# A change to a kernel

A Trainium2 kernel in raw Bass. Each change is traced through the code before it is run; then its result is given, and at the end why.

## The inputs

From the reference program:

~~~python
kernel_name = 'mk_lm_tower_d1_tok_ids768_r4_19dda6'
~~~

The reference program's inputs, by name, type and shape:

~~~text
x: int32 [8, 256]
L0_tok_embed_table: float32 [12565, 64]
L0_tok_proj_up: float32 [192, 64]
L0_attn_Wq: float32 [192, 192]
L0_attn_bq: float32 [192]
L0_attn_Wk: float32 [192, 192]
L0_attn_bk: float32 [192]
L0_attn_Wv: float32 [192, 192]
L0_attn_bv: float32 [192]
L0_ffn_Wg: float32 [192, 4]
L0_ffn_bg: float32 [4]
L0_ffn_We: float32 [4, 192, 4]
L0_ffn_be: float32 [4, 4]
L0_ffn_W1: float32 [4, 4, 192, 768]
L0_ffn_b1: float32 [4, 4, 768]
L0_ffn_W2: float32 [4, 4, 768, 192]
L0_ffn_b2: float32 [4, 4, 192]
L0_ffn_Wp: float32 [192, 192]
L0_ffn_bp: float32 [192]
L0_ffn_gamma: float32 [192]
L0_ffn_beta: float32 [192]
~~~

## The kernel

This version passes the check below. Parts that the changes do not touch are left out, as marked.

~~~python
from contextlib import ExitStack
import numpy as np
import concourse.bass as bass
from concourse import mybir
F32 = mybir.dt.float32
F16 = mybir.dt.float16
BF16 = mybir.dt.bfloat16
I32 = mybir.dt.int32
U32 = mybir.dt.uint32
ALU = mybir.AluOpType
ACT = mybir.ActivationFunctionType
AX = mybir.AxisListType
P = 128
EPS = 1e-5
def at_least(eng, sem, count):
    if isinstance(count, int) and count <= 0:
        return
    eng.wait_ge(sem, count)
def lm_tower(nc, x, table, proj, Wq, bq, Wk, bk, Wv, bv, Wg, bg, We, be, W1, b1, W2, b2, Wp, bp, gamma, beta, out):
    B, S = x.shape
    VOCAB, RANK = table.shape
    D = proj.shape[0]
    G, E = We.shape[0], We.shape[2]
    H = W1.shape[3]
    NT = B * S // P
    TOKENS = NT * P
    CB = S // P
    DR = D - P
    D1 = D + 1
    R1 = RANK + 1
    DL = D + 4 * (1 + G)
    EX = G * E
    K = 2
    HC = H // P
    C = 1 + G
    SLOTS = 4
    ROUNDS = -(-(K * TOKENS // P + EX - 1) // SLOTS)
    ST = ROUNDS * SLOTS
    STP = ST + 2 * SLOTS
    GROUP = 8
    LOAD1, LOAD2 = 48, 16
    DG = D // DR
    BUSY = 9
    LATE = 3
    EARLY = (B - LATE) * CB
    FULL = K * TOKENS // P // SLOTS
    AHEAD = (FULL + 1) * SLOTS - 1
    assert (CB, RANK, K) == (2, 64, 2) and HC * P == H and S == CB * P
    ROW = 2 * D
    HB = HC // 2
    x_rows = nc.dram_tensor("x_rows", [TOKENS, ROW], F32).ap()
    y_rows = nc.dram_tensor("y_rows", [K * TOKENS + SLOTS * P, D], F32).ap()
    with ExitStack() as ctx:
        def sb(name, shape, dt=F32):
            return ctx.enter_context(nc.sbuf_tensor(name, shape, dt))
        def sem(name):
            return ctx.enter_context(nc.semaphore(name))
        diff = sb("diff", [P, P])
        ident = sb("ident", [P, P])
        before = sb("before", [P, P], BF16)
        ones = sb("ones", [P, P], BF16)
        lane = sb("lane", [P, P], F16)
        rank4 = sb("rank4", [P, G])
        step_i = sb("step_i", [P, 3], I32)
        step_f = sb("step_f", [P, 2])
        later = sb("later", [P, SLOTS - 1])
        fill = sb("fill", [P, SLOTS - 1])
        carry = sb("carry", [P, EX, NT])
        row_id = sb("row_id", [P, K, NT])
        dump = sb("dump", [P, ROUNDS, SLOTS])
        ids = sb("ids", [P, NT], I32)
        proj_s = sb("proj_s", [D // 2, 2, 2, RANK])
        projT = sb("projT", [P, D])
        PcT = sb("PcT", [P, CB, D])
        PT = sb("PT", [P, CB, DL])
        Pc = sb("Pc", [D // 2, 2, RANK])
        pmean = sb("pmean", [P, 8])
        mean_w = sb("mean_w", [D // 2, D // 2])
        vkq = sb("vkq", [D // 2, 3, 2, D1])
        vkqT = sb("vkqT", [D // 2, 3, 2, D])
        vkqc = sb("vkqc", [D // 2, 3, 2, R1])
        M1T = sb("M1T", [P, R1])
        M2 = sb("M2", [P, DL])
        gates = sb("gates", [D // 2, 2, C, 4])
        gates_c = sb("gates_c", [D // 2, 2, 4 * C])
        gate_b = sb("gate_b", [P, C, 4])
        Wp_m = sb("Wp_m", [P, D])
        Wp_r = sb("Wp_r", [DR + EX + 1, D])
        b2_s = sb("b2_s", [EX, D])
        b2T_m = sb("b2T_m", [P, EX])
        b2T_r = sb("b2T_r", [DR, EX])
        b2p = sb("b2p", [EX, D])
        gam = sb("gam", [P, D])
        bet = sb("bet", [P, D])
        emb = sb("emb", [P, NT, RANK])
        lowT = sb("lowT", [P, B, P])
        h2 = sb("h2", [P, NT, D])
        lh = sb("lh", [P, 2, CB, R1])
        lT = sb("lT", [P, 2, CB * P])
        gram = sb("gram", [P, 2, R1])
        gv = sb("gv", [P, 2, DL])
        bb = sb("bb", [P, 2, DL])
        x2 = sb("x2", [P, NT, D])
        raw = sb("raw", [P, NT, 4 * C])
        mu2, rs2 = sb("mu2", [P, NT]), sb("rs2", [P, NT])
        stats = sb("stats", [P, 2, CB, 6])
        mv = sb("mv", [P, 3 + LATE, CB, 2])
        ve = sb("ve", [P, 3 + LATE, CB])
        sd = sb("sd", [P, 3 + LATE, CB])
        rs = sb("rs", [P, 3 + LATE, CB])
        tn = sb("tn", [P, 3 + LATE, CB])
        lg = sb("lg", [P, NT * C, 4])
        runs_known, steps_known, pos_step = (sem(n) for n in ("runs_known", "steps_known", "pos_step"))
        rows_done = sem("rows_done")
        hot_own, hot_row = sem("hot_own"), sem("hot_row")
        experts_counted, experts_mm, tokens_known = (sem(n) for n in (
            "experts_counted", "experts_mm", "tokens_known"))
        lx = sb("lx", [P, NT * C, 4])
        r4 = sb("r4", [P, NT * C])
        pr = sb("pr", [P, NT, C, 4])
        pmax = sb("pmax", [P, NT, C])
        first = sb("first", [P, NT, C, 4])
        pr_v, first_v = (a[:, :, :, :].rearrange("p i c e -> p (i c) e") for a in (pr, first))
        pmax_v = pmax[:, :, :].rearrange("p i c -> p (i c)")
        key = sb("key", [P, NT * C, 4])
        kmax = sb("kmax", [P, NT * C])
        pg2 = sb("pg2", [P, NT, G])
        second = sb("second", [P, NT, G])
        gmax2 = sb("gmax2", [P, NT])
        sel = sb("sel", [P, K, NT, EX])
        both = sb("both", [P, NT, EX], BF16)
        wg_ = sb("wg_", [P, NT, G])
        wk = sb("wk", [P, K, NT])
        upto = sb("upto", [P, EX, NT])
        count_i = sb("count_i", [P, 2, EX], I32)
        tiles_e = sb("tiles_e", [P, EX])
        end_e = sb("end_e", [P, EX])
        unit = sb("unit", [P, EX])
        base_e = sb("base_e", [P, EX])
        run_i = sb("run_i", [P, 2, SLOTS - 1], I32)
        run = sb("run", [P, SLOTS - 1])
        run_end = sb("run_end", [P, SLOTS - 1])
        run_step = sb("run_step", [P, SLOTS - 1])
        skipped = sb("skipped", [P, SLOTS - 1])
        tile_of = sb("tile_of", [P, 1])
        beyond = sb("beyond", [P, SLOTS - 1, K * NT])
        moved = sb("moved", [P, K * NT])
        slot_h = sb("slot_h", [P, K * NT], F16)
        step_h = sb("step_h", [P, K * NT], F16)
        rows_h = sb("rows_h", [P, K * NT], F16)
        past = sb("past", [P, EX])
        expert_f = sb("expert_f", [P, 1])
        expert = sb("expert", [1, STP], I32)
        tiles_used = sb("tiles_used", [1, 1], I32)
        steps_loaded = sb("steps_loaded", [1, 1], I32)
        place = sb("place", [P, NT, EX])
        placed = sb("placed", [P, K, NT, EX])
        slot_f = sb("slot_f", [P, K * NT])
        slot_i = sb("slot_i", [P, K * NT], I32)
        slot_t = sb("slot_t", [P, 2, K * NT], I32)
        slot_p = sb("slot_p", [P, 2, K * NT])
        inv = sb("inv", [P, 4, ST])
        token_of = sb("token_of", [P, STP], I32)
        dest_of = sb("dest_of", [P, ST], I32)
        mixw = sb("mixw", [P, NT, D + EX + 1])
        wsel = sb("wsel", [P, NT, EX])
        xg = [sb(f"xg{u}", [P, ROW]) for u in range(SLOTS)]
        xs = [sb(f"xs{u}", [P, DG, P]) for u in range(2)]
        W1_s = [sb(f"W1_s{u}", [P, DG, H // 2]) for u in range(SLOTS)]
        b1_s = [sb(f"b1_s{u}", [P, HC]) for u in range(SLOTS)]
        W2_s = [sb(f"W2_s{u}", [P, HC, D]) for u in range(SLOTS)]
        hT = [sb(f"hT{u}", [P, H]) for u in range(2)]
        yo = [sb(f"yo{u}", [P, D]) for u in range(SLOTS)]
        ys = sb("ys", [P, K, NT, D])
        room = ys[:, 0, :, :].rearrange("p i d -> p (i d)").bitcast(F16)
        hot_lane = room[:, 0:K * NT * P].rearrange("p (m l) -> p m l", l=P)
        hot_tile = room[:, K * NT * P:K * NT * (P + ST)].rearrange("p (m t) -> p m t", t=ST)
        stats_w = sb("stats_w", [P, 2, 8])
        ss3, ve3, sd3_s, rs3, tn3 = (sb(n, [P, NT]) for n in ("ss3", "ve3", "sd3_s", "rs3", "tn3"))
        mixT_m = sb("mixT_m", [P, 2, P])
        mixT_r = sb("mixT_r", [DR + EX + 1, 2, P])
        idle = sb("idle", [P, 8])
        warm = sb("warm", [P, P])
        fin = ys[:, 0, :, :]
        pA = [ctx.enter_context(nc.psum_tensor(f"pA{u}", [P, 1024], F32)) for u in range(2)]
        pX = [ctx.enter_context(nc.psum_tensor(f"pX{u}", [P, 512], F32)) for u in range(2)]
        pY = [ctx.enter_context(nc.psum_tensor(f"pY{u}", [P, 512], F32)) for u in range(2)]
        def units(v, j):
            return pA[v][:, 512 * (j // HB) + j % HB * P:512 * (j // HB) + (j % HB + 1) * P]
        ps_low = pX[1][:, 0:P]
        ps_hc = pA[0][:, 512:512 + CB * D].rearrange("p (c d) -> p c d", c=CB)
        ps_lT = pA[1][0:R1, 0:CB * P]
        ps_g = pX[0][0:R1, 0:R1]
        ps_v = pX[0][0:R1, P:P + DL]
        ps_b = pY[0][0:R1, 0:DL]
        ps_o = pY[1][:, 0:CB * DL].rearrange("p (c d) -> p c d", c=CB)
        ps_pr = pA[1][:, 0:D]
        ps_mean = pA[1][0:D // 2, 512:512 + RANK]
        ps_w = [ps[0:D // 2, 0:2 * D].rearrange("p (b n) -> p b n", b=2) for ps in (pX[0], pY[0], pY[1])]
        ps_m2 = pY[1][0:RANK, 0:D]
        ps_vkqc = pY[0][0:D // 2, 0:6 * RANK].rearrange("p (m a r) -> p m a r", m=3, a=2)
        ps_gmean = pA[1][0:D // 2, 512 + P:512 + P + 4 * C]
        ps_M2g, ps_PTg = pA[1][0:R1, 512 + 2 * P:512 + 2 * P + 4 * C], pA[1][:, 512 + 3 * P:512 + 3 * P + 4 * C]
        ps_m1 = pY[1][0:R1, 0:R1]
        ps_2m, ps_2r = pY[0][:, D:D + EX], pY[0][0:DR, D + EX:D + 2 * EX]
        ps_2p = pY[1][0:EX, 0:D]
        ps_rank = pX[0][:, 0:NT * EX].rearrange("p (i e) -> p i e", e=EX)
        ps_tot = pX[1][:, 0:NT * EX].rearrange("p (e i) -> p e i", e=EX)
        ps_inv = pY[0][:, 0:ST]
        ps_expert_row = pY[1][0:1, 0:P]
        ps_experts = pY[1][0:1, 0:STP]
        def ps_y(i):
            banks = [pY[0], pY[1], pA[0][:, 0:512], pA[0][:, 512:1024], pA[1][:, 0:512], pA[1][:, 512:1024]]
            return banks[i // 2 % 6][:, i % 2 * D:(i % 2 + 1) * D]
        GROUPS = [(0, 4), (4, 8), (8, 12), (12, 14), (14, 16)]
        ROOT_AT = {hi + 4: (g, lo, hi) for g, (lo, hi) in enumerate(GROUPS)}
        ids_in = sem("ids_in")
        gathered = [sem(f"gathered{b}") for b in range(B)]
        proj_in, vkq_in, gate_in, tail_in, b2_in, b2p_in = (sem(n) for n in (
            "proj_in", "vkq_in", "gate_in", "tail_in", "b2_in", "b2p_in"))
        consts, idle_set, warm_set = sem("consts"), sem("idle_set"), sem("warm_set")
        dve_done = sem("dve_done")
        masks = sem("masks")
        zeros, PT_done = sem("zeros"), sem("PT_done")
        projT_mm, projT_ev, mean_mm, PcT_done, Pc_done = (sem(n) for n in (
            "projT_mm", "projT_ev", "mean_mm", "PcT_done", "Pc_done"))
        vkqT_mm, vkqT_ev, M2_mm, M2_ev, kq_mm, kq_ev, M1_mm, M1_ev, kq_bias = (sem(n) for n in (
            "vkqT_mm", "vkqT_ev", "M2_mm", "M2_ev", "kq_mm", "kq_ev", "M1_mm", "M1_ev", "kq_bias"))
        b2T_mm, b2T_ev, b2p_mm, b2p_ev = (sem(n) for n in ("b2T_mm", "b2T_ev", "b2p_mm", "b2p_ev"))
        low_mm, low_ev = sem("low_mm"), sem("low_ev")
        h_mm, h_read, l_done = sem("h_mm"), sem("h_read"), sem("l_done")
        var12, sd12 = sem("var12"), sem("sd12")
        lT_mm, lT_ev = sem("lT_mm"), sem("lT_ev")
        gram_mm, gram_ev = sem("gram_mm"), sem("gram_ev")
        gv_mm, gv_ev = sem("gv_mm"), sem("gv_ev")
        bb_mm, bb_ev = sem("bb_mm"), sem("bb_ev")
        att_mm, h2_ev, x2_done = sem("att_mm"), sem("h2_ev"), sem("x2_done")
        x2_out = sem("x2_out")
        norm2 = sem("norm2")
        gate_b_in, gmean_mm, gates_done, gates_mm = (sem(n) for n in ("gate_b_in", "gmean_mm", "gates_done", "gates_mm"))
        lg_ready, lg_exp = sem("lg_ready"), sem("lg_exp")
        picked, counted = sem("picked"), sem("counted")
        hot, inv_mm, routed, pool_done, slots_known, ends_known, experts_known, proj_twice = (sem(n) for n in (
            "hot", "inv_mm", "routed", "pool_done", "slots_known", "ends_known", "experts_known", "proj_twice"))
        resid = sem("resid")
        pool_passed = sem("pool_passed")
        tok_in = [sem(f"tok_in{u}") for u in range(SLOTS)]
        w1_in = [sem(f"w1_in{u}") for u in range(SLOTS)]
        w2_in = [sem(f"w2_in{u}") for u in range(SLOTS)]
        sent = [sem(f"sent{u}") for u in range(SLOTS)]
        xs_mm, xs_ev, up_mm, gelu_done, down_mm, y_ev = (sem(n) for n in (
            "xs_mm", "xs_ev", "up_mm", "gelu_done", "down_mm", "y_ev"))
        moe_done, y_half, pe_passed = sem("moe_done"), sem("y_half"), sem("pe_passed")
        ys_in = [sem(f"ys_in{b}") for b in range(B)]
        y1w, mix_done, mixT_mm, mixT_ev, proj_mm, fin_done, fin_out = (sem(n) for n in (
            "y1w", "mix_done", "mixT_mm", "mixT_ev", "proj_mm", "fin_done", "fin_out"))
        var3, sd3, squared, z_done, centred = (sem(n) for n in ("var3", "sd3", "squared", "z_done", "centred"))
        W1_e = W1.rearrange("g e d h -> (g e) d h")
        b1_e = b1.rearrange("g e h -> (g e) h")
        W2_e = W2.rearrange("g e (j p) d -> (g e) p j d", p=P)
        x_store = x_rows.rearrange("(p i) d -> p i d", i=NT)
        y_load = y_rows[0:K * TOKENS, :].rearrange("(k p i) d -> k p i d", k=K, i=NT)
        out_b = out.rearrange("b (p c) d -> b p c d", c=CB)
        STEPS = B + 3
        def stage(s, off):
            return 0 <= s - off < B
        def norms(s):
            return slice(0, 2 if stage(s, 3) else 1) if s < B else slice(3, 3 + LATE)
        def tiles_in_use(eng):
            eng.wait_ge(experts_known, 1)
            return eng.value_load(tiles_used[0:1, 0:1], min_val=FULL * SLOTS, max_val=ST)
        block = ctx.enter_context(nc.Block())
        @block.sync
        def _(sp):
            with nc.allow_non_contiguous_dma(reason="small weights and ids"):
                sp.dma_start(ids[:, :].rearrange("p (b c) -> p b c", c=CB),
                             x.rearrange("b (p c) -> p b c", c=CB)).then_inc(ids_in, 16)
                sp.dma_start(proj_s[:, :, 0, :], proj.rearrange("(p a) r -> p a r", a=2)).then_inc(proj_in, 16)
                for n, (w, b) in enumerate(((Wv, bv), (Wk, bk), (Wq, bq))):
                    sp.dma_start(vkq[:, n, :, 0:D], w.rearrange("(p a) d -> p a d", a=2)).then_inc(vkq_in, 16)
                for n, b in enumerate((bv, bk, bq)):
                    sp.dma_start(vkq[:, n, :, D:D1], b.rearrange("(p a o) -> p a o", a=2, o=1)).then_inc(vkq_in, 16)
                sp.wait_ge(zeros, 1)
                sp.dma_start(M2[RANK:R1, 0:D], bv.rearrange("(a d) -> a d", a=1)).then_inc(vkq_in, 16)
                we = We.rearrange("g d e -> d g e")
                sp.dma_start(gates[:, :, 0, :], Wg.rearrange("(p a) e -> p a e", a=2)).then_inc(gate_in, 16)
                for a in range(2):
                    sp.dma_start(gates[:, a, 1:C, :], we.rearrange("(p a) g e -> a p g e", a=2)[a]).then_inc(gate_in, 16)
                sp.dma_start(gate_b[:, 0, :], bg.partition_broadcast(P)).then_inc(gate_b_in, 16)
                sp.dma_start(gate_b[:, 1:C, :], be.partition_broadcast(P)).then_inc(gate_b_in, 16)
                sp.dma_start(b2_s[:, :], b2.rearrange("g e d -> (g e) d")).then_inc(b2_in, 16)
                sp.dma_start(Wp_m[:, :], Wp[0:P, :]).then_inc(b2_in, 16)
                sp.dma_start(Wp_r[0:DR, :], Wp[P:D, :]).then_inc(b2_in, 16)
                sp.dma_start(Wp_r[DR + EX:DR + EX + 1, :], bp.rearrange("(a d) -> a d", a=1)).then_inc(tail_in, 16)
                sp.dma_start(gam[:, :], gamma.partition_broadcast(P)).then_inc(tail_in, 16)
                sp.dma_start(bet[:, :], beta.partition_broadcast(P)).then_inc(tail_in, 16)
            for b in range(B):
                sp.wait_ge(x2_done, b + 1)
                rows = slice(CB * b, CB * b + CB)
                for twin in range(2):
                    sp.dma_start(x_store[:, rows, :].rearrange("p i (g n f) -> p i g n f", g=DG, n=2)[:, :, :, twin, :],
                                 x2[:, rows, :].rearrange("p i (g f) -> p i g f", g=DG)).then_inc(x2_out, 16)
            sp.wait_ge(b2p_ev, 1)
            sp.dma_start(Wp_r[DR:DR + EX, :], b2p[:, :]).then_inc(b2p_in, 16)
            sp.wait_ge(experts_known, 1)
            sp.wait_ge(runs_known, 1)
            def load(t, u):
                e = sp.value_load(expert[0:1, bass.ds(t, 1)], min_val=0, max_val=EX - 1)
                for n in range(2):
                    sp.dma_start(W1_s[u][n * DR:(n + 1) * DR, :, :], W1_e[bass.ds(e, 1), :, n * H // 2:(n + 1) * H // 2].rearrange(
                        "a (g f) h -> (a f) g h", g=DG)).then_inc(w1_in[u], 16)
                with nc.allow_non_contiguous_dma(reason="one expert's bias in columns"):
                    sp.dma_start(b1_s[u][:, :], b1_e[bass.ds(e, 1), :].rearrange("a (j p) -> p (a j)", p=P)).then_inc(w1_in[u], 16)
                sp.dma_start(W2_s[u][:, :, :], W2_e[bass.ds(e, 1)].rearrange("a p j d -> (a p) j d")).then_inc(w2_in[u], 16)
            for t in range(SLOTS):
                if t == SLOTS - 2:
                    sp.wait_ge(pool_passed, 2)
                load(t, t)
            def renew(t, v):
                new = sp.value_load(expert[0:1, bass.ds(t, 1)], min_val=0, max_val=EX - 1)
                old = sp.value_load(expert[0:1, bass.ds(t - SLOTS, 1)], min_val=0, max_val=EX - 1)
                with sp.If(new != old):
                    load(t, v)
                with sp.Else():
                    sp.sem_inc(w1_in[v], LOAD1)
                    sp.sem_inc(w2_in[v], LOAD2)
            def body(t, u):
                sp.wait_ge(down_mm, t)
                renew(t + SLOTS - 1, (u + SLOTS - 1) % SLOTS)
            for u in range(1, SLOTS):
                body(u, u)
            with sp.Fori(1, FULL) as i:
                for u in range(SLOTS):
                    body(i * SLOTS + u, u)
            used = tiles_in_use(sp)
            with sp.Fori(FULL, ROUNDS) as i:
                for u in range(SLOTS):
                    v = (u + SLOTS - 1) % SLOTS
                    with sp.If(used > i * SLOTS + u + SLOTS - 1):
                        sp.wait_ge(down_mm, i * SLOTS + u)
                        renew(i * SLOTS + u + SLOTS - 1, v)
            loaded = sp.value_load(steps_loaded[0:1, 0:1], min_val=AHEAD, max_val=ST)
            for u in range(SLOTS):
                sp.wait_ge(w1_in[u], (loaded + (SLOTS - 1 - u)) // SLOTS * LOAD1)
            for u in range(SLOTS):
                sp.wait_ge(sent[u], (used + (SLOTS - 1 - u)) // SLOTS * 16)
            sp.sem_inc(moe_done, 1)
            for b in range(B):
                sp.dma_start(ys[:, :, CB * b:CB * b + CB, :].rearrange("p k i d -> p k (i d)"),
                             y_load[:, :, CB * b:CB * b + CB, :].rearrange("k p i d -> p k (i d)")).then_inc(ys_in[b], 16)
            for b in range(B):
                sp.wait_ge(fin_done, b + 1)
                sp.dma_start(out_b[b], fin[:, CB * b:CB * b + CB, :]).then_inc(fin_out, 16)
            sp.wait_ge(fin_out, 16 * B)
        @block.gpsimd
        def _(pool):
            iota = dict(allow_small_or_imprecise_dtypes=True)
            pool.iota(diff[:, :], [[1, P]], base=0, channel_multiplier=-1, **iota).then_inc(consts, 1)
            pool.iota(step_i[:, 0:1], [[0, 1]], base=0, channel_multiplier=1).then_inc(consts, 1)
            pool.wait_ge(ids_in, 16)
            for i in range(NT):
                pool.indirect_dma_start(emb[:, i, :], None, table, bass.IndirectOffsetOnAxis(
                    ap=ids[:, i:i + 1].bitcast(U32), axis=0)).then_inc(gathered[i // CB], 16)
            pool.iota(lane[:, :], [[1, P]], base=0, channel_multiplier=0, **iota).then_inc(consts, 1)
            pool.iota(rank4[:, :], [[-1, G]], base=G, channel_multiplier=0, **iota).then_inc(consts, 1)
            pool.iota(fill[:, :], [[-1, SLOTS - 1]], base=SLOTS - 1, channel_multiplier=0, **iota).then_inc(consts, 1)
            pool.iota(row_id[:, 0, :], [[1, NT]], base=1, channel_multiplier=NT, **iota).then_inc(consts, 1)
            pool.iota(row_id[:, 1, :], [[-1, NT]], base=-1, channel_multiplier=-NT, **iota).then_inc(consts, 1)
            pool.iota(dump[:, :, :], [[0, ROUNDS], [P, SLOTS]], base=K * TOKENS, channel_multiplier=1, **iota).then_inc(consts, 1)
            pool.memset(token_of[:, ST:STP], 0).then_inc(consts, 1)
            for i in range(NT):
                if i % CB == 0:
                    pool.wait_ge(norm2, i // CB + 1)
                ins = pool.tensor_scalar(x2[:, i, 0:D], h2[:, i, :], mu2[:, i:i + 1], rs2[:, i:i + 1], ALU.subtract, ALU.mult)
                if i % CB == CB - 1:
                    ins.then_inc(x2_done, 1)
            pool.wait_ge(ends_known, 1)
            pool.wait_ge(masks, 3)
            pool.wait_ge(runs_known, 1)
            steps = [0]
            def linked(ins):
                steps[0] += 1
                ins.then_inc(pool_done, 1)
                pool.wait_ge(pool_done, steps[0])
            linked(pool.tensor_tensor(skipped[:, :], later[:, :], run[:, :], ALU.mult))
            into = step_f[:, 0:1]
            for k in range(SLOTS - 1):
                linked(pool.tensor_tensor(tile_of[:, :], into, skipped[:, k:k + 1], ALU.add))
                into = tile_of[:, :]
            linked(pool.tensor_tensor(past[:, :], tile_of[:, :].to_broadcast([P, EX]), end_e[:, :], ALU.subtract))
            linked(pool.tensor_scalar(past[:, :], past[:, :], 0.0, None, ALU.is_ge))
            width = EX // 2
            while width:
                into = past[:, 0:width] if width > 1 else expert_f[:, :]
                linked(pool.tensor_tensor(into, past[:, 0:width], past[:, width:2 * width], ALU.add))
                width //= 2
            pool.tensor_scalar(expert_f[:, :], expert_f[:, :], float(EX - 1), None, ALU.min).then_inc(experts_counted, 1)
            pool.tensor_copy(rows_h[:, :], row_id[:, :, :].rearrange("p k i -> p (k i)")).then_inc(rows_done, 1)
            pool.wait_ge(rows_done, 1)
            for q in range(K * NT // GROUP):
                ms = slice(q * GROUP, (q + 1) * GROUP)
                pool.wait_ge(hot_own, q + 1)
                pool.tensor_tensor(hot_tile[:, ms, :], hot_tile[:, ms, :],
                                   rows_h[:, ms].unsqueeze(2).to_broadcast([P, GROUP, ST]), ALU.mult).then_inc(hot_row, 1)
            pool.wait_ge(tokens_known, 1)
            pool.wait_ge(x2_out, 32 * B)
            def gather(t):
                u = t % SLOTS
                at_least(pool, xs_mm, t - SLOTS + 1)
                pool.indirect_dma_start(xg[u][:, :], None, x_rows, bass.IndirectOffsetOnAxis(
                    ap=token_of[:, t:t + 1].bitcast(U32), axis=0)).then_inc(tok_in[u], 16)
            def scatter(t):
                u = t % SLOTS
                pool.wait_ge(y_ev, t + 1)
                pool.indirect_dma_start(y_rows, bass.IndirectOffsetOnAxis(
                    ap=dest_of[:, t:t + 1].bitcast(U32), axis=0), yo[u][:, :], None).then_inc(sent[u], 16)
            for t in range(SLOTS):
                gather(t)
                pool.sem_inc(pool_passed, 1)
            pool.wait_ge(tail_in, 48)
            pool.wait_ge(x2_done, B)
            pool.tensor_tensor(h2[:, :, :], h2[:, :, :], bet[:, :].unsqueeze(1).to_broadcast([P, NT, D]),
                               ALU.add).then_inc(resid, 1)
            pool.wait_ge(routed, 1)
            used = tiles_in_use(pool)
            loaded = pool.value_load(steps_loaded[0:1, 0:1], min_val=AHEAD, max_val=ST)
            gather(SLOTS)
            gather(SLOTS + 1)
            for t in range(ST):
                ahead = t + SLOTS + 2
                if ahead < FULL * SLOTS + 2:
                    gather(ahead)
                elif ahead < ST + 2:
                    with pool.If(used > ahead - 2):
                        gather(ahead)
                if t < FULL * SLOTS:
                    scatter(t)
                else:
                    with pool.If(used > t):
                        scatter(t)
            for u in range(SLOTS):
                pool.wait_ge(w2_in[u], (loaded + (SLOTS - 1 - u)) // SLOTS * LOAD2)
                pool.wait_ge(tok_in[u], (used + (SLOTS + 1 - u)) // SLOTS * 16)
        @block.scalar
        def _(act):
            def copy(dst, src, s=None):
                ins = nc.scalar.activation(dst, src, ACT.Copy)
                if s is not None:
                    ins.then_inc(s, 1)
            loads = [0]
            def load_table(function):
                loads[0] += 1
                nc.scalar.activation(idle[:, loads[0]:loads[0] + 1], idle[:, 0:1], function)
            def exponentials(lo, hi):
                act.wait_ge(lg_ready, 1 if lo == 0 else 2)
                nc.scalar.activation(lg[:, C * lo:C * hi, :], lx[:, C * lo:C * hi, :], ACT.Exp).then_inc(lg_exp, 1)
            act.wait_ge(projT_mm, 1)
            act.wait_ge(zeros, 1)
            copy(projT[:, :].rearrange("q (p a) -> q a p", a=2), ps_pr.rearrange("q (a p) -> q a p", a=2), projT_ev)
            act.wait_ge(projT_ev, 1)
            for c in range(CB):
                rows = slice(c * RANK, (c + 1) * RANK)
                copy(PT[rows, c, 0:D], projT[rows, :], PT_done)
            act.wait_ge(idle_set, 1)
            load_table(ACT.Sqrt)
            def low_turned(b):
                act.wait_ge(low_mm, b + 1)
                copy(lowT[:, b, :], ps_low, low_ev)
            def roots(s, count):
                act.wait_ge(var12, count)
                nc.scalar.activation(sd[:, norms(s), :], ve[:, norms(s), :], ACT.Sqrt).then_inc(sd12, 1)
            low_turned(0)
            for s in range(STEPS):
                if s == 0:
                    for m in range(3):
                        act.wait_ge(vkqT_mm, m + 1)
                        copy(vkqT[:, m, :, :], ps_w[m], vkqT_ev)
                if stage(s, 2):
                    b = s - 2
                    act.wait_ge(gram_mm, b + 1)
                    at_least(act, gv_mm, b - 1)
                    copy(gram[0:R1, b % 2, :], ps_g, gram_ev)
                    act.wait_ge(lT_mm, b + 1)
                    at_least(act, att_mm, b - 1)
                    copy(lT[0:R1, b % 2, :], ps_lT, lT_ev)
                if stage(s, 0) and s > 0:
                    low_turned(s)
                if s == B + 1:
                    exponentials(0, EARLY)
                if stage(s, 3):
                    b = s - 3
                    act.wait_ge(att_mm, b + 1)
                    copy(h2[:, CB * b:CB * b + CB, :], ps_o[:, :, 0:D])
                    copy(raw[:, CB * b:CB * b + CB, :], ps_o[:, :, D:DL], h2_ev)
                if stage(s, 2):
                    b = s - 2
                    act.wait_ge(gv_mm, b + 1)
                    at_least(act, bb_mm, b - 1)
                    copy(gv[0:R1, b % 2, :], ps_v, gv_ev)
                    act.wait_ge(bb_mm, b + 1)
                    at_least(act, att_mm, b - 1)
                    copy(bb[0:R1, b % 2, :], ps_b, bb_ev)
                if s < B:
                    roots(s, s + 1)
                if s == 1:
                    act.wait_ge(M2_mm, 1)
                    copy(M2[0:RANK, 0:D].rearrange("q (p a) -> q a p", a=2), ps_m2.rearrange("q (a p) -> q a p", a=2), M2_ev)
                    act.wait_ge(kq_mm, 1)
                    copy(vkqc[:, :, :, 0:RANK], ps_vkqc, kq_ev)
                    act.wait_ge(M1_mm, 1)
                    nc.scalar.activation(M1T[0:R1, :], ps_m1, ACT.Copy, scale=float(D) ** -0.5).then_inc(M1_ev, 1)
                    act.wait_ge(gates_mm, 1)
                    copy(M2[0:R1, D:DL], ps_M2g, M2_ev)
                    for c in range(CB):
                        rows = slice(c * RANK, (c + 1) * RANK)
                        copy(PT[rows, c, D:DL], ps_PTg[rows, :], PT_done)
                if s == B:
                    load_table(ACT.Exp)
                if s == B + 1:
                    load_table(ACT.Sqrt)
            roots(B + 2, B + 1)
            load_table(ACT.Exp)
            act.wait_ge(b2T_mm, 1)
            copy(b2T_m[:, :], ps_2m)
            copy(b2T_r[:, :], ps_2r, b2T_ev)
            exponentials(EARLY, NT)
            load_table(ACT.Gelu)
            act.wait_ge(b2p_mm, 1)
            copy(b2p[:, :], ps_2p, b2p_ev)
            act.wait_ge(experts_mm, 1)
            copy(expert[:, :], ps_experts)
            copy(tiles_used[:, :], end_e[0:1, EX - 1:EX], experts_known)
            def body(t, u, loads):
                v = u % 2
                act.wait_ge(up_mm, t + 1)
                at_least(act, down_mm, t - 1)
                act.wait_ge(w1_in[u], loads)
                for j in range(HC):
                    ins = nc.scalar.activation(hT[v][:, j * P:(j + 1) * P], units(v, j), ACT.Gelu, bias=b1_s[u][:, j:j + 1])
                ins.then_inc(gelu_done, 1)
            for u in range(SLOTS):
                body(u, u, LOAD1)
# ... lines 543 to 551 left out
            def scaled(i):
                act.wait_ge(ys_in[i // CB], 16)
                nc.scalar.activation(ys[:, 0, i, :], ys[:, 0, i, :], ACT.Copy, scale=wk[:, 0, i:i + 1]).then_inc(y1w, 1)
            def turned_mix(j):
                act.wait_ge(mixT_mm, j + 1)
                at_least(act, proj_mm, j - 1)
                copy(mixT_m[:, j % 2, :], pX[j % 2][:, 0:P])
                copy(mixT_r[:, j % 2, :], pX[j % 2][0:DR + EX + 1, P:2 * P], mixT_ev)
            def square(i):
                act.wait_ge(proj_mm, i // 2 * 2 + 2)
                nc.scalar.activation(ys[:, 1, i, :], ps_y(i), ACT.Square, accum_out=ss3[:, i:i + 1]).then_inc(squared, 1)
# ... lines 563 to 574 left out
        def _(dve):
            made = [0]
            def link(ins):
                made[0] += 1
                ins.then_inc(dve_done, 1)
                dve.wait_ge(dve_done, made[0])
# ... lines 581 to 616 left out
            def root_input(n, ready):
                nc.vector.tensor_scalar(ve[:, n, :], mv[:, n, :, 1], EPS, 0.25, ALU.add, ALU.mult).then_inc(ready, 1)
            def newton(n):
                link(nc.vector.tensor_tensor(tn[:, n, :], rs[:, n, :], ve[:, n, :], ALU.mult))
                return nc.vector.tensor_tensor(tn[:, n, :], tn[:, n, :], sd[:, n, :], ALU.add)
            def inverse_root(n, root, count):
                dve.wait_ge(root, count)
                link(nc.vector.reciprocal(rs[:, n, :], sd[:, n, :]))
                link(newton(n))
                link(nc.vector.reciprocal(rs[:, n, :], tn[:, n, :]))
            V = nc.vector
            def exponents(lo, hi, n):
                rows = slice(C * lo, C * hi)
                N = C * (hi - lo)
                lg_v = lg[:, rows, :].rearrange("p (i c) e -> p i (c e)", c=C)
                link(V.tensor_tensor(lg_v, raw[:, lo:hi, :], rs2[:, lo:hi].unsqueeze(2).to_broadcast([P, hi - lo, 4 * C]), ALU.mult))
                link(V.tensor_tensor(lg_v, lg_v, gate_b[:, :, :].rearrange("p c e -> p (c e)").unsqueeze(1).to_broadcast(
                    [P, hi - lo, 4 * C]), ALU.add))
                link(V.tensor_reduce(r4[:, rows], lg[:, rows, :], AX.X, ALU.max))
                V.tensor_tensor(lx[:, rows, :], lg[:, rows, :], r4[:, rows].unsqueeze(2).to_broadcast([P, N, 4]),
                                ALU.subtract).then_inc(lg_ready, 1)
            def probabilities(lo, hi, n):
                rows = slice(C * lo, C * hi)
                N = C * (hi - lo)
                dve.wait_ge(lg_exp, n)
                link(V.tensor_reduce(r4[:, rows], lg[:, rows, :], AX.X, ALU.add))
                link(V.reciprocal(r4[:, rows], r4[:, rows]))
                link(V.tensor_tensor(pr_v[:, rows, :], lg[:, rows, :], r4[:, rows].unsqueeze(2).to_broadcast([P, N, 4]),
                                     ALU.mult))
            def top(chosen, best, prob, n, keys, kbest):
                link(V.tensor_reduce(best, prob, AX.X, ALU.max))
                link(V.tensor_tensor(chosen, prob, best.unsqueeze(2).to_broadcast([P, n, 4]), ALU.is_equal))
                link(V.tensor_tensor(keys, chosen, rank4[:, :].unsqueeze(1).to_broadcast([P, n, 4]), ALU.mult))
                link(V.tensor_reduce(kbest, keys, AX.X, ALU.max))
                return V.tensor_tensor(chosen, keys, kbest.unsqueeze(2).to_broadcast([P, n, 4]), ALU.is_equal)
            def pick(lo, hi):
                rows, tiles, n = slice(C * lo, C * hi), slice(lo, hi), hi - lo
                link(top(first_v[:, rows, :], pmax_v[:, rows], pr_v[:, rows, :], C * n, key[:, rows, :], kmax[:, rows]))
                link(V.scalar_tensor_tensor(out=pg2[:, tiles, :], in0=first[:, tiles, 0, :], scalar=-4.0,
                                            in1=pr[:, tiles, 0, :], op0=ALU.mult, op1=ALU.add))
                link(top(second[:, tiles, :], gmax2[:, tiles], pg2[:, tiles, :], n, key[:, 0:n, :], kmax[:, 0:n]))
                for k, group in enumerate((first[:, tiles, 0, :], second[:, tiles, :])):
                    ins = V.tensor_tensor(sel[:, k, tiles, :].rearrange("p i (g e) -> p i g e", g=G),
                                          group.unsqueeze(3).to_broadcast([P, n, G, E]), first[:, tiles, 1:C, :], ALU.mult)
                link(ins)
                return V.tensor_tensor(both[:, tiles, :], sel[:, 0, tiles, :], sel[:, 1, tiles, :], ALU.add)
            for s in range(STEPS):
# ... lines 664 to 699 left out
                if stage(s, 3):
                    tiles = slice(CB * (s - 3), CB * (s - 2))
                    V.tensor_copy(mu2[:, tiles], mv[:, 1, :, 0])
                    link(V.tensor_copy(rs2[:, tiles], rs[:, 1, :]))
                    dve.sem_inc(norm2, 1)
                if s == 0:
                    dve.wait_ge(gmean_mm, 1)
# ... lines 707 to 712 left out
            link(V.tensor_copy(rs2[:, EARLY:NT].rearrange("p (b c) -> p b c", c=CB), rs[:, ns, :]))
            dve.sem_inc(norm2, LATE)
            exponents(EARLY, NT, 2)
            probabilities(EARLY, NT, 2)
# ... lines 717 to 745 left out
            def one_hots(hots, numbers, lo, hi):
                shape = [P, hi - lo, hots.shape[2]]
                return V.tensor_tensor(hots[:, lo:hi, :], lane[:, 0:shape[2]].unsqueeze(1).to_broadcast(shape),
                                       numbers[:, lo:hi].unsqueeze(2).to_broadcast(shape), ALU.is_equal)
            def hot_lanes(lo, hi):
                one_hots(hot_lane, slot_h, lo, hi).then_inc(hot, hi - lo)
# ... lines 752 to 791 left out
            def turned(t, v):
                dve.wait_ge(xs_mm, t + 1)
                at_least(dve, up_mm, t - 1)
                for n in range(2):
                    ins = V.tensor_copy(xs[v][:, :, n * DR:(n + 1) * DR], pX[n][:, 0:D].rearrange("p (g t) -> p g t", g=DG))
                ins.then_inc(xs_ev, 1)
            turned(0, 0)
            turned(1, 1)
            def body(t, u, i):
                v = u % 2
                turned(t + 2, v)
                dve.wait_ge(down_mm, t + 1)
                at_least(dve, sent[u], 16 * i)
                V.tensor_copy(yo[u][:, :], pY[0][:, 0:D]).then_inc(y_half, 1)
                dve.wait_ge(y_half, t + 1)
                V.tensor_tensor(yo[u][:, :], pY[1][:, 0:D], yo[u][:, :], ALU.add).then_inc(y_ev, 1)
# ... lines 808 to 829 left out
            def mix(i):
                dve.wait_ge(y1w, i + 1)
                V.scalar_tensor_tensor(out=mixw[:, i, 0:D], in0=ys[:, 1, i, :], scalar=wk[:, 1, i:i + 1],
                                       in1=ys[:, 0, i, :], op0=ALU.mult, op1=ALU.add).then_inc(mix_done, 1)
            def scaled_down(i):
                dve.wait_ge(proj_mm, i + 1)
                V.scalar_tensor_tensor(out=fin[:, i, :], in0=ps_y(i), scalar=rs3[:, i:i + 1], in1=gam[:, :],
                                       op0=ALU.mult, op1=ALU.mult).then_inc(z_done, 1)
                if i % CB == CB - 1:
                    tiles = slice(i + 1 - CB, i + 1)
                    dve.wait_ge(z_done, i + 1)
                    V.tensor_tensor(fin[:, tiles, :], fin[:, tiles, :], h2[:, tiles, :], ALU.add).then_inc(fin_done, 1)
# ... lines 842 to 862 left out
        def _(pe):
            def two(out_ap, m_l, m_r, r_l, r_r):
                pe.matmul(out_ap, m_l, r_l, start=True, stop=False)
                return pe.matmul(out_ap, m_r, r_r, start=False, stop=True)
            def fill_idle(count, tile):
                for _ in range(count):
                    pe.matmul(pX[0][:, 0:P], tile, tile, start=True, stop=True)
# ... lines 870 to 896 left out
            def halves(out_ap, lhsT, rhs):
                for c in range(2):
                    mm = pe.matmul(out_ap, lhsT(c), rhs(c), start=(c == 0), stop=(c == 1))
                return mm
# ... lines 901 to 916 left out
            def low_turn(b):
                pe.wait_ge(gathered[b], 16 * CB)
                at_least(pe, low_ev, b)
                pe.transpose(ps_low, emb[:, CB * b:CB * b + CB, :].rearrange("p c r -> p (c r)"),
                             ident[:, :]).then_inc(low_mm, 1)
# ... lines 922 to 993 left out
            def keep_busy(scratch):
                for _ in range(BUSY):
                    pe.matmul(scratch, ident[:, :], ident[:, :], start=True, stop=True)
            keep_busy(pA[1][:, 0:P])
            half_rows = [slice(n * DR, (n + 1) * DR) for n in range(2)]
            def turn(t, u, loads):
                pe.wait_ge(tok_in[u], loads)
                at_least(pe, xs_ev, t)
                pe.sem_inc(pe_passed, 1)
                for g in range(DG):
                    for n, rows in enumerate(half_rows):
                        mm = pe.transpose(pX[n][:, g * DR:(g + 1) * DR], xg[u][rows, g * P:(g + 1) * P], ident[rows, rows])
                mm.then_inc(xs_mm, 1)
            def up(t, u, loads):
                v = u % 2
                pe.wait_ge(xs_ev, t + 1)
                pe.wait_ge(w1_in[u], loads)
                at_least(pe, gelu_done, t - 1)
                pe.sem_inc(pe_passed, 1)
                for g in range(DG):
                    for j in range(HB):
                        for n, rows in enumerate(half_rows):
                            mm = pe.matmul(units(v, n * HB + j), W1_s[u][rows, g, j * P:(j + 1) * P], xs[v][rows, g, :],
                                           start=(g == 0 and j == 0), stop=(g == DG - 1), skip_group_check=True)
                mm.then_inc(up_mm, 1)
            def down(t, u, loads):
                v = u % 2
                pe.wait_ge(w2_in[u], loads)
                pe.wait_ge(gelu_done, t + 1)
                at_least(pe, y_ev, t)
                pe.sem_inc(pe_passed, 1)
                for j in range(HC):
                    for n, rows in enumerate(half_rows):
                        mm = pe.matmul(pY[n][:, 0:D], hT[v][rows, j * P:(j + 1) * P], W2_s[u][rows, j, :],
                                       start=(j == 0), stop=(j == HC - 1))
                mm.then_inc(down_mm, 1)
            turn(0, 0, 16)
            up(0, 0, LOAD1)
            turn(1, 1, 16)
            def next_up(t, u, i):
                up(t + 1, (u + 1) % SLOTS, LOAD1 * (i + (2 if u == SLOTS - 1 else 1)))
            def next_turn(t, u, i):
                turn(t + 2, (u + 2) % SLOTS, 16 * (i + (2 if u >= SLOTS - 2 else 1)))
            def body(t, u, i):
                next_turn(t, u, i)
                next_up(t, u, i)
                down(t, u, LOAD2 * (i + 1))
# ... lines 1041 to 1068 left out
_INS = ["x", "L0_tok_embed_table", "L0_tok_proj_up", "L0_attn_Wq", "L0_attn_bq", "L0_attn_Wk", "L0_attn_bk", "L0_attn_Wv",
        "L0_attn_bv", "L0_ffn_Wg", "L0_ffn_bg", "L0_ffn_We", "L0_ffn_be", "L0_ffn_W1", "L0_ffn_b1", "L0_ffn_W2",
        "L0_ffn_b2", "L0_ffn_Wp", "L0_ffn_bp", "L0_ffn_gamma", "L0_ffn_beta"]
def kernel(**inputs):
# ... lines 1073 to 1076 left out
    for name in _INS:
        a = np.ascontiguousarray(inputs[name])
        arrays[f"in_{name}_dram"] = a
        args.append(nc.dram_tensor(f"in_{name}_dram", a.shape, mybir.dt.from_np(a.dtype), kind="ExternalInput").ap())
    shape = (*inputs["x"].shape, inputs["L0_tok_proj_up"].shape[0])
    out = nc.dram_tensor("out_0_dram", shape, F32, kind="ExternalOutput").ap()
# ... lines 1083 to 1086 left out
~~~

## The check

Each version is built for the chip and then run in the instruction-level simulator with its race detector on. The run must end, and the outputs must be finite and agree with the reference within bounds. A version can fail by a data race, a semaphore race, a deadlock, NaN or inf, wrong values, a read of memory that it has not written, or a refusal by the build. The simulator fills memory that was never written with NaN and refuses most reads of bytes that still belong to an earlier tile.

## Change 1, to the kernel above

~~~diff
--- before.py
+++ after.py
@@ -250,6 +250,7 @@
         sent = [sem(f"sent{u}") for u in range(SLOTS)]
         xs_mm, xs_ev, up_mm, gelu_done, down_mm, y_ev = (sem(n) for n in (
             "xs_mm", "xs_ev", "up_mm", "gelu_done", "down_mm", "y_ev"))
+        w1_free, w2_free = sem("w1_free"), sem("w2_free")
         moe_done, y_half, pe_passed = sem("moe_done"), sem("y_half"), sem("pe_passed")
         ys_in = [sem(f"ys_in{b}") for b in range(B)]
         y1w, mix_done, mixT_mm, mixT_ev, proj_mm, fin_done, fin_out = (sem(n) for n in (
@@ -304,29 +305,36 @@
             sp.dma_start(Wp_r[DR:DR + EX, :], b2p[:, :]).then_inc(b2p_in, 16)
             sp.wait_ge(experts_known, 1)
             sp.wait_ge(runs_known, 1)
-            def load(t, u):
-                e = sp.value_load(expert[0:1, bass.ds(t, 1)], min_val=0, max_val=EX - 1)
+            def load_w1(e, u):
                 for n in range(2):
                     sp.dma_start(W1_s[u][n * DR:(n + 1) * DR, :, :], W1_e[bass.ds(e, 1), :, n * H // 2:(n + 1) * H // 2].rearrange(
                         "a (g f) h -> (a f) g h", g=DG)).then_inc(w1_in[u], 16)
                 with nc.allow_non_contiguous_dma(reason="one expert's bias in columns"):
                     sp.dma_start(b1_s[u][:, :], b1_e[bass.ds(e, 1), :].rearrange("a (j p) -> p (a j)", p=P)).then_inc(w1_in[u], 16)
+            def load_w2(e, u):
                 sp.dma_start(W2_s[u][:, :, :], W2_e[bass.ds(e, 1)].rearrange("a p j d -> (a p) j d")).then_inc(w2_in[u], 16)
             for t in range(SLOTS):
                 if t == SLOTS - 2:
                     sp.wait_ge(pool_passed, 2)
-                load(t, t)
-            def renew(t, v):
+                e = sp.value_load(expert[0:1, bass.ds(t, 1)], min_val=0, max_val=EX - 1)
+                load_w1(e, t)
+                load_w2(e, t)
+            def renew(t, v, free):
                 new = sp.value_load(expert[0:1, bass.ds(t, 1)], min_val=0, max_val=EX - 1)
                 old = sp.value_load(expert[0:1, bass.ds(t - SLOTS, 1)], min_val=0, max_val=EX - 1)
+                sp.wait_ge(gelu_done, free)
+                sp.sem_inc(w1_free, 1)
                 with sp.If(new != old):
-                    load(t, v)
+                    load_w1(new, v)
+                    sp.wait_ge(down_mm, free)
+                    sp.sem_inc(w2_free, 1)
+                    load_w2(new, v)
                 with sp.Else():
                     sp.sem_inc(w1_in[v], LOAD1)
+                    sp.wait_ge(down_mm, free)
                     sp.sem_inc(w2_in[v], LOAD2)
             def body(t, u):
-                sp.wait_ge(down_mm, t)
-                renew(t + SLOTS - 1, (u + SLOTS - 1) % SLOTS)
+                renew(t + SLOTS - 1, (u + SLOTS - 1) % SLOTS, t)
             for u in range(1, SLOTS):
                 body(u, u)
             with sp.Fori(1, FULL) as i:
@@ -337,8 +345,7 @@
                 for u in range(SLOTS):
                     v = (u + SLOTS - 1) % SLOTS
                     with sp.If(used > i * SLOTS + u + SLOTS - 1):
-                        sp.wait_ge(down_mm, i * SLOTS + u)
-                        renew(i * SLOTS + u + SLOTS - 1, v)
+                        renew(i * SLOTS + u + SLOTS - 1, v, i * SLOTS + u)
             loaded = sp.value_load(steps_loaded[0:1, 0:1], min_val=AHEAD, max_val=ST)
             for u in range(SLOTS):
                 sp.wait_ge(w1_in[u], (loaded + (SLOTS - 1 - u)) // SLOTS * LOAD1)
~~~

### Trace

1. The hunks in order.
 - Hunk 1 creates semaphores `w1_free` and `w2_free`.
 - Hunk 2 splits `load` into `load_w1(e, u)` (`W1_s[u]`, `b1_s[u]`, `w1_in[u]` by 3×16) and `load_w2(e, u)` (`W2_s[u]`, `w2_in[u]` by 16). The expert number becomes an argument.
 - In the first four loads, `value_load` moves into the loop.
 - `renew(t, v, free)` waits on `gelu_done` before the W1 part and on `down_mm` before the W2 part. `body` loses its own `down_mm` wait.
 - Hunk 3 does the same in the dynamic rounds, with `free = i * SLOTS + u`.

2. New names. `sem("w1_free")` and `sem("w2_free")` stand before the block, where `sem` is defined. `GROUPS` ends at 16, so NT is 16 and B is 8. The printed semaphores then come to about 132, and two more make 134. The Trainium skill's overview gives 256 per NeuronCore, of which some are reserved; 134 still leaves room. SP only increments them and nothing printed waits on them, so no wait can be met wrongly through them.

3. Initial loads. For t = 0..3 the `pool_passed` wait still precedes t = 2. Then `e` is read from `expert[0, t]`, after `sp.wait_ge(experts_known, 1)`. Both load functions receive that `e`, and each slot still gets 48 on `w1_in` and 16 on `w2_in`. The sequence of DMAs is as before.

4. Which tile's reads must be over before slot v is rewritten? Take the first trip, `body(1, 1)`: `renew(4, 0, 1)`. Slot 0 held tile 0, and the wait is `gelu_done >= 1`. `W1_s[0]` is read by `up(0)`, whose last matmul does `mm.then_inc(up_mm, 1)`. ACT's body for tile 0 begins with `act.wait_ge(up_mm, t + 1)`, that is 1, and its last activation increments `gelu_done`. So `gelu_done >= 1` follows `up_mm >= 1`. The skill's TensorE page says matmuls start and complete in program order, so the last one covers the earlier reads of `W1_s[0]`.

5. `b1_s[0]` is read by all HC activations, and only the last carries the increment. Does that cover the earlier columns? The skill's PSUM page calls ScalarE's queue strict FIFO, and the increment sits on an engine instruction, not on a trailing nop. `down` already needs the same increment to cover every column of `hT`. The old `down_mm` wait reached the bias reads through this very increment, because `down(0)` waits for `gelu_done` at 1. The bias link is therefore the same one, taken directly.

6. A middle trip: i = 1, u = 0 gives t = 4, `renew(7, 3, 4)`. Slot 3 held tile 3, and `gelu_done >= 4` means tiles 0..3 are through. u = 3 gives t = 7, `renew(10, 2, 7)`: slot 2 held tile 6, and count 7 covers tile 6. The last static trip, t = 4·FULL − 1, waits for 4·FULL − 1 and rewrites the slot of tile 4·FULL − 2. The index relation holds on every trip.

7. `W2_s[v]` is still read by `down(t-1)` after `gelu_done` reaches t. Can it be overwritten early? In the If branch, `sp.wait_ge(down_mm, free)` and `sp.sem_inc(w2_free, 1)` stand before `load_w2(new, v)`. For t = 4, `down_mm >= 4` means `down(3)` has finished, its increment being on its last matmul. The DMA is issued only after SP passes the wait, so `W2_s` keeps its old protection.

8. Does the earlier raise of `w1_in[v]` clash with a wait? Its waiters are `up` on PE, ACT's gelu body, and SP itself at the end. For slot 0, second use, the count goes from 48 to 96. The waits for 48 belong to `up(0)` and ACT's tile 0. PE passes its wait before the matmuls that raise `up_mm`; ACT passes `act.wait_ge(w1_in[u], loads)` before the activations that raise `gelu_done`. Both precede `gelu_done >= 1`, hence the new increment. In the Else branch `sp.sem_inc(w1_in[v], LOAD1)` also follows that wait, and the three earlier DMAs had completed because 48 was needed in full. The skill's DMA page warns that two DMAs in flight on one semaphore can fill each other's count. Here three share one, but the wait is for their full sum, and the next set begins only after that sum was consumed.

9. `w2_in[v]` is waited on by `down` before its matmuls and by Pool at the end. Both branches increment it after `down_mm >= free`, hence after PE passed the preceding count. Pool's final waits ask for totals; the number of renews is unchanged, so the totals computed from `loaded` still apply. The Else branch raises 48 and 16 exactly once each.

10. Could SP's stop inside `renew` close a cycle? After W1 of tile 7 is issued, SP waits for `down_mm >= 4`, which needs `down(3)`: W2 of tile 3 (loaded at the start), `gelu_done` 4 (already met) and `y_ev` 3. PE's body at t = 3 issues `next_turn` for tile 5 and `next_up` for tile 4 before `down(3)`. Tile 4's W1 came from `renew(4, 0, 1)`, three trips earlier. `y_ev` on DVE waits for `sent`, which Pool supplies; DVE's `turned(t + 2)` precedes it and needs `xs_mm` from tile 5's turn. None needs the SP renewal that is waiting. The new `gelu_done` wait is also implied by the old `down_mm` wait, so it adds no later event.

11. Dynamic rounds. With `used > i * SLOTS + u + SLOTS - 1`, tile `i * SLOTS + u − 1` exists, so both counts arrive. The PE and ACT dynamic loops lie in left-out lines; the diff leaves them alone. `free` is a loop expression handed to `wait_ge`, as the removed line handed the same expression. `new` is bounded by 0 and EX − 1 and feeds `bass.ds(e, 1)` as the reloaded value did. Both branches sit below the `value_load` that defines it, and `expert` is not rewritten by printed code after `experts_known`.

12. Weighing. Counts, operands, totals and the dependency graph agree. The riskiest new access is the W1 and bias DMA into slot v while `down(t-1)` still runs. It is closed by `sp.wait_ge(gelu_done, free)`, since `gelu_done` at t follows `up_mm` at t and the last bias read, while `W2_s` stays behind `down_mm`. The forecast is a pass, with a small remainder for the unseen loops.

Verdict before the run: it passes the check (chance of passing: 89 in 100).

### Result

The version passed the check. It also gave the right result on a Trainium2 chip.

## Why change 1 passed

A near version failed with a semaphore race:

~~~text
SemaphoreRace: SP (I-241) increments semaphore 191:w1_in0 from 48 to 96 and is not ordered after PE (I-3323)'s wait for it >= 48, which can be met by SP (I-114) (incremented it to 16), SP (I-119) (incremented it to 32), SP (I-124) (incremented it to 48) and also by this update: on hardware the wait may pass after either.
~~~

From that version to this one:

~~~diff
--- before.py
+++ after.py
@@ -251,4 +251,5 @@
         xs_mm, xs_ev, up_mm, gelu_done, down_mm, y_ev = (sem(n) for n in (
             "xs_mm", "xs_ev", "up_mm", "gelu_done", "down_mm", "y_ev"))
+        w1_free, w2_free = sem("w1_free"), sem("w2_free")
         moe_done, y_half, pe_passed = sem("moe_done"), sem("y_half"), sem("pe_passed")
         ys_in = [sem(f"ys_in{b}") for b in range(B)]
@@ -322,11 +323,14 @@
                 new = sp.value_load(expert[0:1, bass.ds(t, 1)], min_val=0, max_val=EX - 1)
                 old = sp.value_load(expert[0:1, bass.ds(t - SLOTS, 1)], min_val=0, max_val=EX - 1)
+                sp.wait_ge(gelu_done, free)
+                sp.sem_inc(w1_free, 1)
                 with sp.If(new != old):
-                    sp.wait_ge(gelu_done, free)
                     load_w1(new, v)
                     sp.wait_ge(down_mm, free)
+                    sp.sem_inc(w2_free, 1)
                     load_w2(new, v)
                 with sp.Else():
                     sp.sem_inc(w1_in[v], LOAD1)
+                    sp.wait_ge(down_mm, free)
                     sp.sem_inc(w2_in[v], LOAD2)
             def body(t, u):
~~~

The weak place is the Else branch of `renew`. It moves no data, yet `sp.sem_inc(w1_in[v], LOAD1)` raises a count others still wait on. `sp.wait_ge(gelu_done, free)` now stands before `sp.If(new != old)`, so both branches follow it. For slot 0's first renewal `free` is 1. `gelu_done` reaches 1 only after ACT and PE have passed their waits for `w1_in[0]` >= 48: ACT waits before its activations, and ACT's `act.wait_ge(up_mm, t + 1)` follows PE's matmuls. The rise to 96 therefore cannot satisfy the wait for 48.

In the near version that wait stood only inside the If. The message's single step from 48 to 96 is `LOAD1` at once, so I-241 is the Else increment. PE's I-3323 is likely the wait in `up(0, 0, LOAD1)`, which the early 48 could meet before the three load DMAs landed. The rule behind the message: an increment that an earlier wait did not count must be ordered after that wait or after the increments that the wait counted. This one was ordered after neither.

The Else also gained `sp.wait_ge(down_mm, free)` before raising `w2_in[v]`. The near version lacked it, so a like race there is likely, but no message names it. W2's overwrite stays behind `down_mm` in the If. What the unwaited `w1_free` and `w2_free` increments add is not shown by any run.

The trace in hindsight. The outcome was reached by the right cause: step 8 follows the rise from 48 to 96 in both branches and puts the waits of PE and ACT before it; step 9 does so for `w2_in`.

Step 10 is false in one detail. It says `turned(t + 2)` "needs `xs_mm` from tile 5's turn", but `down(3)` needs `y_ev` 3, which comes from DVE's tile 2: `turned(4)`, `xs_mm` >= 5, tile 4's turn. The same step says "`y_ev` on DVE waits for `sent`"; assuming the first round has i = 0, that count is 0 and `at_least` returns. The absence of a cycle stands.

Step 2's 132 semaphores recount correctly. Steps 8 and 11 lean on left-out PE and ACT loops; the pass settles them for the simulator, and the chip gave the right result.

To carry over. When a wait is moved into a conditional that skips a DMA load, check that the increment in the branch which only raises the semaphore by hand is also ordered, for every earlier wait on it, after that wait or after the increments that the wait counted.
